# Two-layer bidirectional decay scan with gated low-rank and top-two expert layers

A Trainium2 kernel in raw Bass, and a series of changes to it. Each change is traced through the code, then its result is given.

The kernel takes four batches through two layers, each a forward and a backward decayed scan, a sigmoid gate and a feed-forward part: a gated low-rank layer first, then a top-two mixture of eight experts. Each engine has its own instruction stream, with a first turn, a loop over the two middle batches and a last turn; one turn overlaps layer 1 of batch `b`, layer 0 of batch `b + 1` and the experts of batch `b - 1`. VectorE runs the scans, gates and residuals, ScalarE the exponentials and logarithms, GpSimd the numerators and low-part splits, TensorE the products, and the sync engine the DMAs. Buffers such as `fd`, `fn`, `eu`, `sig`, `cond0`, `cond1`, `hs` and the PSUM tensors `acc`, `hb` and `mis` are reused across tiles and batches. Only counted semaphores order the engines, with `s_of(b, l, ct)` giving the running index of a tile.

## The inputs

The reference program's inputs, by name, type and shape:

~~~text
x: float32 [4, 512, 512]
fside_BxSxS_0: float32 [4, 512, 512]
cond_512: float32 [4, 128]
L0_cond_w: float32 [512]
L0_cond_u: float32 [512]
L0_ffn_W: float32 [512, 512]
L0_ffn_gate_w: float32 [8, 512]
L0_ffn_A: float32 [8, 16, 512]
L0_ffn_B: float32 [8, 512, 16]
L1_cond_w: float32 [512]
L1_cond_u: float32 [512]
L1_ffn_router_w: float32 [512, 8]
L1_ffn_Wa: float32 [8, 512, 128]
L1_ffn_Wb: float32 [8, 128, 512]
~~~

## The kernel

This version passes the check below.

~~~python
from contextlib import ExitStack
from math import log
import concourse.bass as bass
from concourse import mybir
F32 = mybir.dt.float32
F32R = mybir.dt.float32r
U32 = mybir.dt.uint32
ALU = mybir.AluOpType
ACT = mybir.ActivationFunctionType
AX = mybir.AxisListType
P = 128
B, T, C = 4, 512, 512
CT = C // P
TT = T // P
NE = 8
RANK0 = 16
ALPHA = 16.0
CLAMP = 30.0
DEN_MIN = 1e-8
X_MIN = -43.0
LN_TINY = 2.0 ** -63
NORM_MIN = 1e-12
SS_SCALE = 2.0 ** 20
SMALL = 10
def build(nc, xT, kT, cond, wu_dram, w_ffn0, gate0, lora_a, lora_b, router1, wa1, wb1, out,
          comb_dram):
    with ExitStack() as ctx:
        def sb(name, shape, dt=F32):
            return ctx.enter_context(nc.sbuf_tensor(name, shape, dt))
        def sem(name):
            return ctx.enter_context(nc.semaphore(name))
        x_sb = sb("x_sb", [P, B * CT * T])
        k_sb = sb("k_sb", [P, CT, T])
        cond0 = sb("cond0", [P, CT, T])
        cond1 = sb("cond1", [P, CT, T])
        cond1_hi = sb("cond1_hi", [P, CT, T], F32R)
        cond1_lo = sb("cond1_lo", [P, CT, T], F32R)
        wffn = sb("wffn", [P, CT, C])
        wgate = sb("wgate", [P, CT, NE])
        wrouter = sb("wrouter", [P, CT, NE])
        wlora_a = sb("wlora_a", [P, CT, P])
        wlora_b = sb("wlora_b", [P, C])
        wa_hi = sb("wa_hi", [P, NE, CT, P], F32R)
        wa_lo = sb("wa_lo", [P, NE, CT, P], F32R)
        wb_hi = sb("wb_hi", [P, NE, C], F32R)
        wb_lo = sb("wb_lo", [P, NE, C], F32R)
        eu = sb("eu", [P, CT, T])
        fd = sb("fd", [P, CT, T])
        fn = sb("fn", [P, CT, T])
        sig = sb("sig", [P, 2, T])
        lora_h = sb("lora_h", [P, T])
        ss = sb("ss", [P, T])
        combT = ss[0:NE, :]
        comb = sb("comb", [P, 4, T])
        hs = sb("hs", [P, 2, T])
        hs_hi = sb("hs_hi", [P, 2, T], F32R)
        hs_lo = sb("hs_lo", [P, 2, T], F32R)
        ident = sb("ident", [P, P])
        ones = sb("ones", [P, 2])
        iota = sb("iota", [P, TT, 2, NE])
        wu = sb("wu", [P, 2, 2, CT])
        dec = sb("dec", [P, B * 2 * CT])
        omd2 = sb("omd2", [P, B * 2 * CT])
        omd2_now = sb("omd2_now", [P, 2 * CT])
        gain_now = sb("gain_now", [P, 2])
        om = sb("om", [P, B * 2 * CT])
        tf = sb("tf", [P, B])
        half = sb("half", [P, B])
        ln_gain = sb("ln_gain", [P, B])
        lntiny = sb("lntiny", [P, 2])
        lg = sb("lg", [P, TT, NE])
        mx_ready = sb("mx_ready", [P, 1])
        mx = sb("mx", [P, TT, 8])
        mi = sb("mi", [P, TT, 8], U32)
        idxf = sb("idxf", [P, TT, 2])
        oh = sb("oh", [P, TT, 2, NE])
        dlt = sb("dlt", [P, TT])
        edl = sb("edl", [P, TT])
        den2 = sb("den2", [P, TT])
        rec2 = sb("rec2", [P, TT])
        wp = sb("wp", [P, TT, 2])
        cw = sb("cw", [P, TT, NE])
        rn = sb("rn", [P, TT])
        acc = ctx.enter_context(nc.psum_tensor("acc", [P, 4, T], F32))
        hb = ctx.enter_context(nc.psum_tensor("hb", [P, 3, T], F32))
        mis = ctx.enter_context(nc.psum_tensor("mis", [P, T], F32))
        lgp = [mis[:, 0:32].rearrange("p (t e) -> p t e", t=TT), mis[:, 32:64].rearrange("p (t e) -> p t e", t=TT)]
        ssp = mis[:, 64:64 + TT]
        stage = x_sb[:, 2 * CT * T:4 * CT * T]
        cond_bc = comb[:, 0, :]
        x_in, c_in, wu_in, wf_in, wg_in = sem("x_in"), sem("c_in"), sem("wu_in"), sem("wf_in"), sem("wg_in")
        raw_in = sem("raw_in")
        k_in = [sem(f"k_in{i}") for i in range(CT)]
        comb_in = [sem(f"comb_in{i}") for i in range(4)]
        comb_out, y_out = sem("comb_out"), sem("y_out")
        consts_done, setup_v, setup_a, decay_done, now_done = (sem(n) for n in ("consts_done", "setup_v", "setup_a", "decay_done", "now_done"))
        kc_done, fwd_done, bwd_done, den_done, ratio_done = (sem(n) for n in ("kc_done", "fwd_done", "bwd_done", "den_done", "ratio_done"))
        exp_done, scaled_done, lnd_done, y_done = (sem(n) for n in ("exp_done", "scaled_done", "lnd_done", "y_done"))
        ekv_done, g_done, num_done = sem("ekv_done"), sem("g_done"), sem("num_done")
        xc_done, sig_exp, sig_ln, sig_done, cond_done = (sem(n) for n in ("xc_done", "sig_exp", "sig_ln", "sig_done", "cond_done"))
        sq_steps, ss_done = sem("sq_steps"), sem("ss_done")
        logits_done, small, edl_done, cw_done = sem("logits_done"), sem("small"), sem("edl_done"), sem("cw_done")
        lnss_done, ssmax_done, rn_done = sem("lnss_done"), sem("ssmax_done"), sem("rn_done")
        lorah_done, wrep_done, wrep_evac, lorah_used = sem("lorah_done"), sem("wrep_done"), sem("wrep_evac"), sem("lorah_used")
        ffn0_done, acc_read, ct_done, ct_evac = sem("ffn0_done"), sem("acc_read"), sem("ct_done"), sem("ct_evac")
        h_done, hs_done, hi_done, lo_done, exp_out_done = (sem(n) for n in ("h_done", "hs_done", "hi_done", "lo_done", "exp_out_done"))
        ffn1_done = sem("ffn1_done")
        c1hi_done, c1lo_done = sem("c1hi_done"), sem("c1lo_done")
        whi_done, wlo_done = sem("whi_done"), sem("wlo_done")
        block = ctx.enter_context(nc.Block())
        def s_of(b, l, ct):
            return b * 8 + (4 * l + ct)
        def x_tile(b, ct):
            if isinstance(b, int):
                return x_sb[:, (b * CT + ct) * T:(b * CT + ct + 1) * T]
            return x_sb[:, bass.ds(b * (CT * T) + ct * T, T)]
        def col(t, b, l, ct):
            if isinstance(b, int):
                i = b * 8 + l * 4 + ct
                return t[:, i:i + 1]
            return t[:, bass.ds(b * 8 + (l * 4 + ct), 1)]
        def isint(b, n):
            return isinstance(b, int) and b == n
        def isfirst(b):
            return isint(b, 0)
        def x1_count(b, o):
            return o + 1 if isfirst(b) else b * 8 + (o - 3)
        def y_count(f, o):
            return 8 * f + o + 5 if isint(f, B - 1) else f * 8 + (o + 9)
        FIRST_TILES = [(0, 0, ct) for ct in range(CT)]
        def tiles_of(b, last):
            own = [(b, 1, ct) for ct in range(CT)]
            return own if last else own + [(b + 1, 0, ct) for ct in range(CT)]
        def turns(eng, turn):
            turn(0, True, False)
            with eng.Fori(1, B - 1) as b:
                turn(b, False, False)
            turn(B - 1, False, True)
        @block.sync
        def _(sp):
            sp.dma_start(cond_bc, cond.partition_broadcast(P)).then_inc(c_in, 16)
            sp.dma_start(wu[:], wu_dram).then_inc(wu_in, 16)
            for ct in range(CT):
                sp.dma_start(k_sb[:, ct, :], kT[0, ct]).then_inc(k_in[ct], 16)
            sp.dma_start(x_sb[:, 0:CT * T], xT[0]).then_inc(x_in, 16)
            sp.dma_start(wgate[:], gate0).then_inc(wf_in, 16)
            sp.dma_start(wlora_a[:], lora_a).then_inc(wf_in, 16)
            sp.dma_start(wffn[:], w_ffn0).then_inc(wf_in, 16)
            sp.dma_start(wlora_b[:], lora_b).then_inc(wf_in, 16)
            sp.dma_start(wrouter[:], router1).then_inc(wf_in, 16)
            sp.wait_ge(x_in, 16)
            sp.dma_start(x_sb[:, CT * T:2 * CT * T], xT[1]).then_inc(x_in, 16)
            sp.dma_start(stage, wa1).then_inc(raw_in, 16)
            def turn(b, first, last):
                if first:
                    sp.wait_ge(wlo_done, 1)
                    sp.dma_start(stage, wb1).then_inc(raw_in, 16)
                else:
                    sp.wait_ge(ct_evac, b)
                    sp.dma_start(comb_dram, combT).then_inc(comb_out, 16)
                    sp.wait_ge(comb_out, b * 16)
                    comb_loads(b - 1, 0)
                if not last:
                    for ct in range(CT):
                        sp.wait_ge(g_done, s_of(b, 1, ct) + 1)
                        sp.dma_start(k_sb[:, ct, :], k_row(b + 1, ct)).then_inc(k_in[ct], 16)
                if first:
                    sp.wait_ge(wlo_done, 2)
                    for n in (2, 3):
                        sp.wait_ge(x_in, 16 * n)
                        sp.dma_start(x_sb[:, n * CT * T:(n + 1) * CT * T], xT[n]).then_inc(x_in, 16)
                else:
                    comb_loads(b - 1, 4)
                    store(b - 1)
            def k_row(b, ct):
                return kT[b, ct] if isinstance(b, int) else kT[bass.ds(b, 1), ct].rearrange("a p t -> (a p) t")
            def comb_loads(f, e0):
                for e in range(e0, e0 + 4):
                    if e >= 4:
                        sp.wait_ge(hs_done, f * 8 + (e - 3))
                    else:
                        sp.wait_ge(ffn1_done, f * 4)
                    sp.dma_start(comb[:, e % 4, :], comb_dram[e, :].partition_broadcast(P)).then_inc(comb_in[e % 4], 16)
            def store(f):
                for o in range(CT):
                    sp.wait_ge(acc_read, y_count(f, o))
                    dst = out[f, :, o, :] if isinstance(f, int) else out[bass.ds(f, 1), :, o, :].rearrange("a p t -> (a p) t")
                    sp.dma_start(dst, x_tile(f, o)).then_inc(y_out, 16)
            turns(sp, turn)
            sp.wait_ge(ct_evac, B)
            sp.dma_start(comb_dram, combT).then_inc(comb_out, 16)
            sp.wait_ge(comb_out, B * 16)
            comb_loads(B - 1, 0)
            comb_loads(B - 1, 4)
            store(B - 1)
            sp.wait_ge(y_out, 16 * B * CT)
        @block.vector
        def _(dve):
            V = nc.vector
            dve.wait_ge(c_in, 16)
            V.tensor_reduce(tf[:], cond_bc.rearrange("p (b d) -> p b d", b=B), AX.X, ALU.add).then_inc(setup_v, 1)
            V.memset(lntiny[:, 0:1], LN_TINY).then_inc(setup_v, 1)
            V.memset(lntiny[:, 1:2], 0.5 * log(SS_SCALE)).then_inc(setup_v, 1)
            dve.wait_ge(setup_a, 3)
            V.tensor_scalar(half[:], tf[:], 1.0, None, ALU.add).then_inc(setup_v, 1)
            dve.wait_ge(setup_v, 4)
            V.reciprocal(tf[:], half[:]).then_inc(setup_v, 1)
            dve.wait_ge(setup_v, 5)
            V.tensor_scalar(half[:], tf[:], 0.5, 0.5, ALU.mult, ALU.add).then_inc(setup_v, 1)
            V.tensor_scalar(ln_gain[:], tf[:], 0.2, 0.8, ALU.mult, ALU.add).then_inc(setup_v, 1)
            dve.wait_ge(setup_v, 6)
            base = wu[:, 0].rearrange("p l c -> p (l c)")
            for b in range(B):
                V.tensor_scalar(dec[:, b * 8:b * 8 + 8], base, half[:, b:b + 1], None, ALU.mult).then_inc(setup_v, 1)
            dve.wait_ge(setup_v, 11)
            V.tensor_scalar(om[:], dec[:], -1.0, 1.0, ALU.mult, ALU.add).then_inc(setup_v, 1)
            dve.wait_ge(setup_v, 12)
            V.scalar_tensor_tensor(omd2[:], dec[:], 1.0, om[:], ALU.add, ALU.mult).then_inc(decay_done, 1)
            dve.wait_ge(decay_done, 1)
            def cut(tile):
                b, l, ct = tile
                dve.wait_ge(k_in[ct], b * 16 + 16)
                if not (isfirst(b) and l == 0):
                    dve.wait_ge(ratio_done, s_of(b, l, ct) - 3)
                V.tensor_scalar(fd[:, ct, :], k_sb[:, ct, :], CLAMP, None, ALU.min).then_inc(kc_done, 1)
                V.tensor_scalar(eu[:, ct, :], k_sb[:, ct, :], wu[:, 1, l, ct:ct + 1], CLAMP, ALU.add, ALU.min).then_inc(kc_done, 1)
            def forward(tile):
                b, l, ct = tile
                d = col(dec, b, l, ct).broadcast_to([P, T])
                dve.wait_ge(ekv_done, s_of(b, l, ct) + 1)
                for f in (fd, fn):
                    V.tensor_tensor_scan(f[:, ct, :], d, f[:, ct, :], 0.0, ALU.mult, ALU.add).then_inc(fwd_done, 1)
            def backward(tile):
                b, l, ct = tile
                s = s_of(b, l, ct)
                d = col(dec, b, l, ct).broadcast_to([P, T - 1])
                for n, f in enumerate((fd, fn)):
                    dve.wait_ge(scaled_done, s * 2 + (n + 1))
                    back = f[:, ct, 0:T - 1][:, ::-1]
                    V.tensor_tensor_scan(back, d, back, f[:, ct, T - 1:T], ALU.mult, ALU.add).then_inc(bwd_done, 1)
                dve.wait_ge(bwd_done, s * 2 + 1)
                dve.wait_ge(exp_done, s * 2 + 2)
                V.tensor_tensor(fd[:, ct, :], fd[:, ct, :], eu[:, ct, :], ALU.add).then_inc(den_done, 1)
            def ratio(tile):
                b, l, ct = tile
                s = s_of(b, l, ct)
                dve.wait_ge(y_done, s + 1)
                dve.wait_ge(num_done, s + 1)
                if l == 1 and not isfirst(b):
                    dve.wait_ge(c1lo_done, b * 4 + (ct - 3))
                    dve.wait_ge(logits_done, b * 2)
                dst = cond1[:, ct, :] if l else fn[:, ct, :]
                V.scalar_tensor_tensor(dst, fd[:, ct, :], 1.0 / DEN_MIN, fn[:, ct, :], ALU.min, ALU.mult).then_inc(ratio_done, 1)
            def cut_x(b, l, ct):
                if l == 0:
                    dve.wait_ge(x_in, b * 16 + 16)
                else:
                    dve.wait_ge(acc_read, x1_count(b, ct))
                if not (isfirst(b) and l == 0 and ct < 2):
                    dve.wait_ge(cond_done, s_of(b, l, ct) - 1)
                V.tensor_scalar(sig[:, ct % 2, :], x_tile(b, ct), X_MIN, None, ALU.max).then_inc(xc_done, 1)
            def condition(b, l, ct):
                s, r2 = s_of(b, l, ct), ct % 2
                dve.wait_ge(sig_done, s + 1)
                dve.wait_ge(ratio_done, s + 1)
                if l == 0:
                    if not isfirst(b):
                        dve.wait_ge(ffn0_done, b * 4)
                    V.tensor_tensor(cond0[:, ct, :], fn[:, ct, :], sig[:, r2, :], ALU.mult).then_inc(cond_done, 1)
                else:
                    V.tensor_tensor(cond1[:, ct, :], cond1[:, ct, :], sig[:, r2, :], ALU.mult).then_inc(cond_done, 1)
            def top2(b, l):
                z = b * 2 + l
                n0 = z * SMALL
                def sync_to(n):
                    dve.wait_ge(small, n0 + n)
                dve.wait_ge(logits_done, z + 1)
                if l == 0:
                    V.tensor_copy(lg[:], lgp[0]).then_inc(small, 1)
                else:
                    dve.wait_ge(lnss_done, b + 1)
                    V.tensor_scalar(rn[:], rn[:], log(NORM_MIN ** 2 * SS_SCALE), None, ALU.max).then_inc(ssmax_done, 1)
                    dve.wait_ge(rn_done, b + 1)
                    V.tensor_tensor(lg[:], lgp[1], rn[:].unsqueeze(2).broadcast_to([P, TT, NE]), ALU.mult).then_inc(small, 1)
                sync_to(1)
                V.memset(mx_ready[:], 0.0)
                for t in range(TT):
                    last = V.max(mx[:, t, :], lg[:, t, :])
                last.then_inc(small, 1)
                sync_to(2)
                V.tensor_tensor(dlt[:], mx[:, :, 1], mx[:, :, 0], ALU.subtract).then_inc(small, 1)
                for t in range(TT):
                    last = V.max_index(mi[:, t, :], mx[:, t, :], lg[:, t, :])
                last.then_inc(small, 1)
                sync_to(4)
                V.tensor_copy(idxf[:], mi[:, :, 0:2]).then_inc(small, 1)
                dve.wait_ge(edl_done, z + 1)
                V.tensor_scalar(den2[:], edl[:], 1.0, None, ALU.add).then_inc(small, 1)
                sync_to(5)
                dve.wait_ge(consts_done, 3 + NE)
                V.tensor_tensor(oh[:], iota[:], idxf[:].unsqueeze(3).broadcast_to([P, TT, 2, NE]), ALU.is_equal).then_inc(small, 1)
                sync_to(6)
                V.reciprocal(rec2[:], den2[:]).then_inc(small, 1)
                sync_to(8)
                gain = ALPHA if l == 0 else 1.0
                V.tensor_scalar(wp[:, :, 0], rec2[:], gain, None, ALU.mult)
                V.scalar_tensor_tensor(wp[:, :, 1], edl[:], gain, rec2[:], ALU.mult, ALU.mult).then_inc(small, 1)
                sync_to(9)
                V.tensor_tensor(oh[:], oh[:], wp[:].unsqueeze(3).broadcast_to([P, TT, 2, NE]), ALU.mult).then_inc(small, 1)
                sync_to(10)
                if l == 0:
                    wide = (oh[:, :, j, :].unsqueeze(3).broadcast_to([P, TT, NE, RANK0]) for j in range(2))
                    V.tensor_tensor(lora_h[:].rearrange("p (t e r) -> p t e r", t=TT, e=NE), *wide, ALU.add).then_inc(cw_done, 1)
                else:
                    V.tensor_tensor(cw[:], oh[:, :, 0, :], oh[:, :, 1, :], ALU.add).then_inc(cw_done, 1)
            def weigh_lora(b):
                dve.wait_ge(lorah_done, b + 1)
                dve.wait_ge(wrep_evac, b + 1)
                V.tensor_tensor(lora_h[:], hb[:, 0, :], lora_h[:], ALU.mult).then_inc(lorah_used, 1)
            def residual0(b):
                for o in range(CT):
                    dve.wait_ge(ffn0_done, b * 4 + (o + 1))
                    V.tensor_tensor(x_tile(b, o), acc[:, o, :], x_tile(b, o), ALU.add).then_inc(acc_read, 1)
            def weigh(f, e):
                n = f * 8 + e
                dve.wait_ge(h_done, n + 1)
                dve.wait_ge(comb_in[e % 4], f * 32 + (e // 4 * 16 + 16))
                if e >= 2:
                    dve.wait_ge(lo_done, n - 1)
                else:
                    dve.wait_ge(ffn1_done, f * 4)
                V.tensor_tensor(hs[:, e % 2, :], hb[:, e % 3, :], comb[:, e % 4, :], ALU.mult).then_inc(hs_done, 1)
            def residual1(f):
                for o in range(CT):
                    dve.wait_ge(ffn1_done, f * 4 + (o + 1))
                    V.tensor_tensor(x_tile(f, o), acc[:, o, :], x_tile(f, o), ALU.add).then_inc(acc_read, 1)
            def finish(tile):
                ratio(tile)
                if tile[1] == 0:
                    condition(*tile)
            def tick(n, tiles, finished=False):
                if 0 <= n + 1 < len(tiles):
                    cut(tiles[n + 1])
                if 0 <= n - 1 < len(tiles) and tiles[n - 1][1] == 0:
                    cut_x(*tiles[n - 1])
                if 0 <= n < len(tiles):
                    forward(tiles[n])
                if 0 <= n - 1 < len(tiles):
                    backward(tiles[n - 1])
                if 0 <= n - 2 < len(tiles) and not finished:
                    finish(tiles[n - 2])
            for n in range(-1, CT + 2):
                tick(n, FIRST_TILES)
            def turn(b, first, last):
                tiles = tiles_of(b, last)
                tick(-1, tiles)
                top2(b, 0)
                tick(0, tiles)
                tick(1, tiles)
                weigh_lora(b)
                tick(2, tiles)
                tick(3, tiles)
                residual0(b)
                cut_x(b, 1, 0)
                cut_x(b, 1, 1)
                tick(4, tiles)
                if not first:
                    weigh(b - 1, 0)
                condition(b, 1, 0)
                condition(b, 1, 1)
                cut_x(b, 1, 2)
                cut_x(b, 1, 3)
                if not first:
                    weigh(b - 1, 1)
                condition(b, 1, 2)
                finish(tiles[3])
                condition(b, 1, 3)
                tick(5, tiles, finished=True)
                for n in range(6, CT + CT + 2):
                    if not first:
                        weigh(b - 1, n - 4)
                    tick(n, tiles)
                if not first:
                    weigh(b - 1, 6)
                    weigh(b - 1, 7)
                    residual1(b - 1)
                top2(b, 1)
            turns(dve, turn)
            for e in range(NE):
                weigh(B - 1, e)
            residual1(B - 1)
        @block.scalar
        def _(act):
            A = nc.scalar.activation
            act.wait_ge(wu_in, 16)
            A(wu[:, 0], wu[:, 0], ACT.Exp).then_inc(setup_a, 1)
            act.wait_ge(setup_a, 1)
            A(wu[:, 0], wu[:, 0], ACT.Exp, scale=-1.0).then_inc(setup_a, 1)
            act.wait_ge(setup_v, 1)
            A(tf[:], tf[:], ACT.Exp, scale=-1.0).then_inc(setup_a, 1)
            def exps(tile):
                b, l, ct = tile
                for n, buf in enumerate((fd, eu)):
                    act.wait_ge(kc_done, s_of(b, l, ct) * 2 + (n + 1))
                    A(buf[:, ct, :], buf[:, ct, :], ACT.Exp).then_inc(exp_done, 1)
            def scale_of(b, l, ct):
                if isinstance(b, int):
                    return col(omd2, b, l, ct)
                return omd2_now[:, (1 - l) * CT + ct:(1 - l) * CT + ct + 1]
            def fetch_now(b):
                A(omd2_now[:], omd2[:, bass.ds(b * 8 + CT, 2 * CT)], ACT.Copy).then_inc(now_done, 1)
                A(gain_now[:], ln_gain[:, bass.ds(b, 2)], ACT.Copy).then_inc(now_done, 1)
                act.wait_ge(now_done, b * 2)
            def scale(tile):
                b, l, ct = tile
                for n, f in enumerate((fd, fn)):
                    act.wait_ge(fwd_done, s_of(b, l, ct) * 2 + (n + 1))
                    A(f[:, ct, 0:T - 1], f[:, ct, 0:T - 1], ACT.Copy, scale=scale_of(b, l, ct)).then_inc(scaled_done, 1)
            def log_den(tile):
                b, l, ct = tile
                act.wait_ge(den_done, s_of(b, l, ct) + 1)
                A(fd[:, ct, :], fd[:, ct, :], ACT.Ln, bias=lntiny[:, 0:1]).then_inc(lnd_done, 1)
            def inverse_den(tile):
                b, l, ct = tile
                act.wait_ge(lnd_done, s_of(b, l, ct) + 1)
                A(fd[:, ct, :], fd[:, ct, :], ACT.Exp, scale=-1.0).then_inc(y_done, 1)
            def sigmoid(tile, step):
                b, l, ct = tile
                s, buf = s_of(b, l, ct), sig[:, ct % 2, :]
                if step == 0:
                    act.wait_ge(xc_done, s + 1)
                    A(buf, buf, ACT.Exp, scale=-1.0).then_inc(sig_exp, 1)
                elif step == 1:
                    act.wait_ge(sig_exp, s + 1)
                    A(buf, buf, ACT.Ln, bias=1.0).then_inc(sig_ln, 1)
                else:
                    act.wait_ge(sig_ln, s + 1)
                    gain = ln_gain[:, b:b + 1] if isinstance(b, int) else gain_now[:, 1 - l:2 - l]
                    A(buf, buf, ACT.Exp, scale=-1.0, bias=gain).then_inc(sig_done, 1)
            def tick(n, tiles):
                if 0 <= n + 1 < len(tiles):
                    exps(tiles[n + 1])
                with_sig = 0 <= n - 1 < len(tiles) and tiles[n - 1][1] == 0
                if with_sig:
                    sigmoid(tiles[n - 1], 0)
                if 0 <= n < len(tiles):
                    scale(tiles[n])
                if with_sig:
                    sigmoid(tiles[n - 1], 1)
                if 0 <= n - 1 < len(tiles):
                    log_den(tiles[n - 1])
                if with_sig:
                    sigmoid(tiles[n - 1], 2)
                if 0 <= n - 1 < len(tiles):
                    inverse_den(tiles[n - 1])
            def edl_step(b, l):
                act.wait_ge(small, (b * 2 + l) * SMALL + 3)
                A(edl[:], dlt[:], ACT.Exp).then_inc(edl_done, 1)
            def split_hi(f, ct):
                if not isfirst(f):
                    act.wait_ge(h_done, f * 8)
                else:
                    act.wait_ge(cond_done, 8)
                A(cond1_hi[:, ct, :], cond1[:, ct, :], ACT.Copy).then_inc(c1hi_done, 1)
            def hi_part(f, e):
                n = f * 8 + e
                act.wait_ge(hs_done, n + 1)
                if e >= 2:
                    act.wait_ge(exp_out_done, f * 7 + (e - 1))
                elif not isfirst(f):
                    act.wait_ge(ffn1_done, f * 4)
                A(hs_hi[:, e % 2, :], hs[:, e % 2, :], ACT.Copy).then_inc(hi_done, 1)
            def gates1(b):
                act.wait_ge(logits_done, b * 2 + 2)
                A(rn[:], ssp, ACT.Ln, scale=SS_SCALE, bias=lntiny[:, 0:1]).then_inc(lnss_done, 1)
                act.wait_ge(ssmax_done, b + 1)
                A(rn[:], rn[:], ACT.Exp, scale=-0.5, bias=lntiny[:, 1:2]).then_inc(rn_done, 1)
                edl_step(b, 1)
            def evac_combT(f):
                act.wait_ge(ct_done, f + 1)
                A(combT, hb[0:NE, 2, :], ACT.Copy).then_inc(ct_evac, 1)
            def weights_hi(which, c):
                act.wait_ge(raw_in, 16 * (which + 1))
                hi = (wa_hi[:].rearrange("p e k r -> p (e k r)"), wb_hi[:].rearrange("p e o -> p (e o)"))[which]
                A(hi[:, c * 1024:(c + 1) * 1024], stage[:, c * 1024:(c + 1) * 1024], ACT.Copy).then_inc(whi_done, 1)
            act.wait_ge(setup_v, 7)
            A(ln_gain[:], ln_gain[:], ACT.Ln).then_inc(setup_a, 1)
            act.wait_ge(setup_a, 4)
            act.wait_ge(decay_done, 1)
            for n in range(-1, CT + 2):
                tick(n, FIRST_TILES)
            def turn(b, first, last):
                tiles = tiles_of(b, last)
                if not first and not last:
                    fetch_now(b)
                tick(-1, tiles)
                edl_step(b, 0)
                if not first:
                    for ct in range(CT):
                        split_hi(b - 1, ct)
                tick(0, tiles)
                if not first:
                    evac_combT(b - 1)
                else:
                    for c in range(4):
                        weights_hi(0, c)
                tick(1, tiles)
                act.wait_ge(wrep_done, b + 1)
                A(lora_h[:], hb[:, 1, :], ACT.Copy).then_inc(wrep_evac, 1)
                tick(2, tiles)
                tick(3, tiles)
                for step in range(3):
                    for ct in range(2):
                        sigmoid((b, 1, ct), step)
                tick(4, tiles)
                if not first:
                    hi_part(b - 1, 0)
                for step in range(3):
                    for ct in range(2, 4):
                        sigmoid((b, 1, ct), step)
                if not first:
                    hi_part(b - 1, 1)
                tick(5, tiles)
                for n in range(6, CT + CT + 2):
                    if not first:
                        hi_part(b - 1, n - 4)
                    tick(n, tiles)
                    if first:
                        weights_hi(1, n - 6)
                if not first:
                    hi_part(b - 1, 6)
                    hi_part(b - 1, 7)
                gates1(b)
            turns(act, turn)
            for ct in range(CT):
                split_hi(B - 1, ct)
            evac_combT(B - 1)
            for e in range(NE):
                hi_part(B - 1, e)
        @block.gpsimd
        def _(pool):
            G = nc.gpsimd
            G.memset(ident[:], 0.0).then_inc(consts_done, 1)
            pool.wait_ge(consts_done, 1)
            G.affine_select(out=ident[:], in_=ident[:], compare_op=ALU.not_equal, fill=1.0, base=0,
                            pattern=[[-1, P]], channel_multiplier=1).then_inc(consts_done, 1)
            G.memset(ones[:], 1.0).then_inc(consts_done, 1)
            for e in range(NE):
                G.memset(iota[:, :, :, e:e + 1], float(e)).then_inc(consts_done, 1)
            def ekv_step(tile):
                b, l, ct = tile
                pool.wait_ge(exp_done, s_of(b, l, ct) * 2 + 1)
                G.tensor_tensor(fn[:, ct, :], fd[:, ct, :], k_sb[:, ct, :], ALU.mult).then_inc(ekv_done, 1)
            def numerator(tile):
                b, l, ct = tile
                s = s_of(b, l, ct)
                pool.wait_ge(den_done, s + 1)
                G.tensor_tensor(eu[:, ct, :], eu[:, ct, :], k_sb[:, ct, :], ALU.mult).then_inc(g_done, 1)
                pool.wait_ge(g_done, s + 1)
                pool.wait_ge(bwd_done, s * 2 + 2)
                G.tensor_tensor(fn[:, ct, :], fn[:, ct, :], eu[:, ct, :], ALU.add).then_inc(num_done, 1)
            def tick(n, tiles):
                if 0 <= n + 1 < len(tiles):
                    ekv_step(tiles[n + 1])
                if 0 <= n - 1 < len(tiles):
                    numerator(tiles[n - 1])
            def split_lo(f, ct):
                pool.wait_ge(c1hi_done, f * 4 + (ct + 1))
                G.tensor_tensor(cond1_lo[:, ct, :], cond1[:, ct, :], cond1_hi[:, ct, :].bitcast(F32), ALU.subtract).then_inc(c1lo_done, 1)
            def lo_part(f, e):
                n = f * 8 + e
                pool.wait_ge(hi_done, n + 1)
                G.tensor_tensor(hs_lo[:, e % 2, :], hs[:, e % 2, :], hs_hi[:, e % 2, :].bitcast(F32), ALU.subtract).then_inc(lo_done, 1)
            def squares(b, ct):
                pool.wait_ge(cond_done, s_of(b, 1, ct) + 1)
                n0 = b * 6
                if ct == 0:
                    if not isfirst(b):
                        pool.wait_ge(comb_out, b * 16)
                    G.tensor_tensor(ss[:], cond1[:, 0, :], cond1[:, 0, :], ALU.mult).then_inc(sq_steps, 1)
                    return
                if ct > 1:
                    pool.wait_ge(sq_steps, n0 + (2 * ct - 1))
                G.tensor_tensor(lora_h[:], cond1[:, ct, :], cond1[:, ct, :], ALU.mult).then_inc(sq_steps, 1)
                pool.wait_ge(sq_steps, n0 + 2 * ct)
                G.tensor_tensor(ss[:], ss[:], lora_h[:], ALU.add).then_inc(ss_done if ct == CT - 1 else sq_steps, 1)
            def weights_lo(which, c):
                pool.wait_ge(whi_done, which * 4 + c + 1)
                hi, lo = ((wa_hi, wa_lo), (wb_hi, wb_lo))[which]
                how = ("p e k r -> p (e k r)", "p e o -> p (e o)")[which]
                part = slice(c * 1024, (c + 1) * 1024)
                last = G.tensor_tensor(lo[:].rearrange(how)[:, part], stage[:, part],
                                       hi[:].rearrange(how)[:, part].bitcast(F32), ALU.subtract)
                if c == 3:
                    last.then_inc(wlo_done, 1)
            for n in range(-1, CT + 2):
                tick(n, FIRST_TILES)
            def turn(b, first, last):
                tiles = tiles_of(b, last)
                tick(-1, tiles)
                if not first:
                    split_lo(b - 1, 0)
                    split_lo(b - 1, 1)
                else:
                    weights_lo(0, 0)
                tick(0, tiles)
                if not first:
                    split_lo(b - 1, 2)
                else:
                    weights_lo(0, 1)
                tick(1, tiles)
                if not first:
                    split_lo(b - 1, 3)
                else:
                    weights_lo(0, 2)
                tick(2, tiles)
                if first:
                    weights_lo(0, 3)
                tick(3, tiles)
                tick(4, tiles)
                if not first:
                    lo_part(b - 1, 0)
                squares(b, 0)
                squares(b, 1)
                if not first:
                    lo_part(b - 1, 1)
                squares(b, 2)
                squares(b, 3)
                tick(5, tiles)
                for n in range(6, CT + CT + 2):
                    if not first:
                        lo_part(b - 1, n - 4)
                    tick(n, tiles)
                    if first:
                        weights_lo(1, n - 6)
                if not first:
                    lo_part(b - 1, 6)
                    lo_part(b - 1, 7)
            turns(pool, turn)
            for ct in range(CT):
                split_lo(B - 1, ct)
            for e in range(NE):
                lo_part(B - 1, e)
        @block.tensor
        def _(pe):
            MM = nc.tensor.matmul
            pe.wait_ge(wf_in, 16 * 5)
            pe.wait_ge(consts_done, 3 + NE)
            def gate0(b):
                pe.wait_ge(cond_done, s_of(b, 0, CT - 1) + 1)
                for k in range(CT):
                    mm = MM(hb[:, 0, :], wlora_a[:, k, :], cond0[:, k, :], start=k == 0, stop=k == CT - 1)
                mm.then_inc(lorah_done, 1)
                if not isfirst(b):
                    pe.wait_ge(small, b * 2 * SMALL - SMALL + 1)
                for t in range(TT):
                    for k in range(CT):
                        mm = MM(lgp[0][:, t, :], cond0[:, k, t * P:(t + 1) * P], wgate[:, k, :], start=k == 0, stop=k == CT - 1)
                mm.then_inc(logits_done, 1)
            def turn_comb(f):
                pe.wait_ge(cw_done, f * 2 + 2)
                for t in range(TT):
                    mm = MM(hb[0:NE, 2, t * P:(t + 1) * P], cw[:, t, :], ident[:], start=True, stop=True)
                mm.then_inc(ct_done, 1)
            def ffn0(b, first):
                for o in range(CT):
                    if o == 1:
                        pe.wait_ge(cw_done, b * 2 + 1)
                        for t in range(TT):
                            mm = MM(hb[:, 1, t * P:(t + 1) * P], lora_h[:, t * P:(t + 1) * P], ident[:], start=True, stop=True)
                        mm.then_inc(wrep_done, 1)
                    if not first:
                        pe.wait_ge(acc_read, b * 8 + (o - 7))
                    for k in range(CT):
                        MM(acc[:, o, :], wffn[:, k, o * P:(o + 1) * P], cond0[:, k, :], start=k == 0, stop=False)
                pe.wait_ge(lorah_used, b + 1)
                for o in range(CT):
                    MM(acc[:, o, :], wlora_b[:, o * P:(o + 1) * P], lora_h[:], start=False, stop=True).then_inc(ffn0_done, 1)
            def hidden(f, e):
                if e == 2:
                    pe.wait_ge(ct_evac, f + 1)
                n = 0
                for k in range(CT):
                    for w, c in ((wa_hi, cond1_hi), (wa_hi, cond1_lo), (wa_lo, cond1_hi)):
                        mm = MM(hb[:, e % 3, :], w[:, e, k, :], c[:, k, :], start=n == 0, stop=n == 3 * CT - 1)
                        n += 1
                mm.then_inc(h_done, 1)
            def expert_out(f, e):
                pe.wait_ge(lo_done, f * 8 + (e + 1))
                for o in range(CT):
                    if e == 0:
                        pe.wait_ge(acc_read, y_count(f - 1, o) if isint(f, B - 1) else x1_count(f + 1, o))
                    for n, (w, h) in enumerate(((wb_hi, hs_hi), (wb_hi, hs_lo), (wb_lo, hs_hi))):
                        mm = MM(acc[:, o, :], w[:, e, o * P:(o + 1) * P], h[:, e % 2, :], start=e == 0 and n == 0,
                                stop=e == NE - 1 and n == 2)
                    if e == NE - 1:
                        mm.then_inc(ffn1_done, 1)
                if e < NE - 1:
                    mm.then_inc(exp_out_done, 1)
            def ffn1(f):
                pe.wait_ge(c1lo_done, f * 4 + 4)
                if isinstance(f, int) and f == 0:
                    pe.wait_ge(wlo_done, 2)
                hidden(f, 0)
                hidden(f, 1)
                for e in range(NE):
                    if e + 2 < NE:
                        hidden(f, e + 2)
                    expert_out(f, e)
            def router1_step(b):
                pe.wait_ge(ss_done, b + 1)
                for t in range(TT):
                    for k in range(CT):
                        MM(lgp[1][:, t, :], cond1[:, k, t * P:(t + 1) * P], wrouter[:, k, :], start=k == 0, stop=k == CT - 1)
                for t in range(TT):
                    mm = MM(ssp[:, t:t + 1], ss[:, t * P:(t + 1) * P], ones[:, 0:1], start=True, stop=True)
                mm.then_inc(logits_done, 1)
            def turn(b, first, last):
                gate0(b)
                if not first:
                    turn_comb(b - 1)
                ffn0(b, first)
                if not first:
                    ffn1(b - 1)
                router1_step(b)
            turns(pe, turn)
            turn_comb(B - 1)
            ffn1(B - 1)
_SHAPES = {
    "xT": (B, P, CT, T), "kT": (B, CT, P, T), "cond": (1, B * P), "wu": (P, 2, 2, CT), "w_ffn0": (P, CT, C),
    "gate0": (P, CT, NE), "lora_a": (P, CT, P), "lora_b": (P, C), "router1": (P, CT, NE),
    "wa1": (P, NE * CT * P), "wb1": (P, NE * C),
}
def kernel(x, fside_BxSxS_0, cond_512, L0_cond_w, L0_cond_u, L0_ffn_W, L0_ffn_gate_w, L0_ffn_A, L0_ffn_B,
           L1_cond_w, L1_cond_u, L1_ffn_router_w, L1_ffn_Wa, L1_ffn_Wb):
    import numpy as np
    import concourse.bacc as bacc
    from concourse.bass_utils import run_bass_kernel_spmd
    def rows(w):
        return np.asarray(w).reshape(CT, P, -1).transpose(1, 0, 2)
    x, k = np.asarray(x), np.asarray(fside_BxSxS_0)
    wu = np.stack([np.asarray(a).reshape(CT, P) for a in (L0_cond_w, L1_cond_w, L0_cond_u, L1_cond_u)])
    data = {
        "xT": x.reshape(B, T, CT, P).transpose(0, 3, 2, 1),
        "kT": k.reshape(B, T, CT, P).transpose(0, 2, 3, 1),
        "cond": np.asarray(cond_512).reshape(1, B * P),
        "wu": wu.reshape(2, 2, CT, P).transpose(3, 0, 1, 2),
        "w_ffn0": rows(np.asarray(L0_ffn_W).T),
        "gate0": rows(np.asarray(L0_ffn_gate_w).T),
        "lora_a": rows(np.asarray(L0_ffn_A).reshape(P, C).T),
        "lora_b": np.asarray(L0_ffn_B).transpose(0, 2, 1).reshape(P, C),
        "router1": rows(L1_ffn_router_w),
        "wa1": np.asarray(L1_ffn_Wa).reshape(NE, CT, P, P).transpose(2, 0, 1, 3).reshape(P, -1),
        "wb1": np.asarray(L1_ffn_Wb).transpose(1, 0, 2).reshape(P, -1),
    }
    nc = bacc.Bacc("TRN2", target_bir_lowering=False, num_devices=1)
    arrays, args = {}, []
    for name, shape in _SHAPES.items():
        arrays[name + "_dram"] = np.ascontiguousarray(data[name])
        args.append(nc.dram_tensor(name + "_dram", shape, F32, kind="ExternalInput").ap())
    out = nc.dram_tensor("out_dram", (B, P, CT, T), F32, kind="ExternalOutput").ap()
    scratch = nc.dram_tensor("comb_dram", (NE, T), F32).ap()
    build(nc, *args, out, scratch)
    r = run_bass_kernel_spmd(nc, [arrays], core_ids=[0])
    got = np.asarray(r.results[0]["out_dram"])
    return np.ascontiguousarray(got.transpose(0, 3, 2, 1)).reshape(B, T, C)
~~~

## The check

Each version is built for the chip and then run in the instruction-level simulator with its race detector on. The run must end, and the outputs must be finite and agree with the reference within bounds. A version can fail by a data race (a PSUM bank conflict among them), a semaphore race, a deadlock, NaN or inf, wrong values, a read of memory that it has not written, or a refusal by the build. The simulator fills memory that was never written with NaN and refuses most reads of bytes that still belong to an earlier tile.

## Change 1, to the kernel above

~~~diff
--- before.py
+++ after.py
@@ -491,8 +491,6 @@
                 tick(n, FIRST_TILES)
             def turn(b, first, last):
                 tiles = tiles_of(b, last)
-                if not first and not last:
-                    fetch_now(b)
                 tick(-1, tiles)
                 edl_step(b, 0)
                 if not first:
@@ -648,15 +646,13 @@
             pe.wait_ge(consts_done, 3 + NE)
             def gate0(b):
                 pe.wait_ge(cond_done, s_of(b, 0, CT - 1) + 1)
-                for k in range(CT):
-                    mm = MM(hb[:, 0, :], wlora_a[:, k, :], cond0[:, k, :], start=k == 0, stop=k == CT - 1)
-                mm.then_inc(lorah_done, 1)
-                if not isfirst(b):
-                    pe.wait_ge(small, b * 2 * SMALL - SMALL + 1)
                 for t in range(TT):
                     for k in range(CT):
                         mm = MM(lgp[0][:, t, :], cond0[:, k, t * P:(t + 1) * P], wgate[:, k, :], start=k == 0, stop=k == CT - 1)
                 mm.then_inc(logits_done, 1)
+                for k in range(CT):
+                    mm = MM(hb[:, 0, :], wlora_a[:, k, :], cond0[:, k, :], start=k == 0, stop=k == CT - 1)
+                mm.then_inc(lorah_done, 1)
             def turn_comb(f):
                 pe.wait_ge(cw_done, f * 2 + 2)
                 for t in range(TT):
~~~

The call of `fetch_now` is removed, and `gate0` issues the logits before the `hb[:, 0, :]` matmuls, without its wait on `small`. Two things are to be checked: whether the matmuls into `lgp[0]` come after the previous turn's reads of `lgp[1]` in the same bank `mis`, and whether `omd2_now` and `gain_now` hold the turn's values when `scale` and `sigmoid` read them.

`mis` is 512 fp32 per partition, 2 KiB, one bank: `lgp[0]` takes columns 0 to 31, `lgp[1]` 32 to 63, `ssp` 64 to 67. In batch 0, `router1_step` raises `logits_done` to 2. That releases `A(rn[:], ssp, ACT.Ln, scale=SS_SCALE, bias=lntiny[:, 0:1])` on ScalarE, and VectorE's read of `lgp[1]` follows `rn_done`.

TensorE goes straight on to `gate0(1)`, whose one wait is `cond_done` at `s_of(1, 0, 3) + 1` = 12. VectorE reaches 12 in `tick(9)` of turn 0, ahead of `top2(0, 1)`. The count therefore says nothing about either read, and the matmul into `lgp[0]` can run while ScalarE reads `ssp`. The Trainium skill's page "PSUM — Partial Sum Buffer" makes any two engines in one bank and quadrant a collision, disjoint columns included.

`omd2_now` and `gain_now` are a second fault, since loop turns read them unfilled. It is met later: the first such `scale` stands behind `edl_step(b, 0)`, which waits for `small` 23, and `top2(1, 0)` gets there only after `gate0(1)` has written its logits.

Verdict: it fails with a data race.

Result: the version failed with a data race.

~~~text
PsumBankConflict: PSUM bank conflict (core 0): PE WRITE(mis) and the earlier Activation READ(mis) both use PSUM bank 7, partitions 0-31, and nothing orders them: the earlier instruction is Activation instruction #123 and engine PE is only synchronized with Activation instructions through #120. Two engines may not access one 2048-byte PSUM bank within the same 32-partition quadrant at the same time, reads included and whether or not their bytes overlap (here partitions 0-127 on Activation and 0-127 on PE): the bank is one single-ported RAM per partition and the hardware does not arbitrate. On trn2 the NEFF runs to completion and NRT reports TRAINIUM_NC_ERROR_TYPE_PSUM_COLLISION (NRT_EXEC_COMPLETED_WITH_ERR, code 1004), a colliding read can return corrupted data and a colliding Activation or DVE write is mostly dropped; measured for every pairing of a PE write, an Activation read or write and a DVE read or write in one block, clean across quadrants and across banks. Order the two with a semaphore wait, or put them on different banks. (neuron-cc's scheduler fences such pairs, in a pass concourse does not run; Tile serializes the accesses to each PSUM bank.)
[cut]
~~~

## Change 2, to the kernel above

This one passes the check and is taken as given; a later change starts from it.

~~~diff
--- before.py
+++ after.py
@@ -457,10 +457,8 @@
                 act.wait_ge(small, (b * 2 + l) * SMALL + 3)
                 A(edl[:], dlt[:], ACT.Exp).then_inc(edl_done, 1)
             def split_hi(f, ct):
-                if not isfirst(f):
-                    act.wait_ge(h_done, f * 8)
-                else:
-                    act.wait_ge(cond_done, 8)
+                act.wait_ge(acc_read, f * 8 + 4)
+                act.wait_ge(cond_done, s_of(f, 1, ct) + 1)
                 A(cond1_hi[:, ct, :], cond1[:, ct, :], ACT.Copy).then_inc(c1hi_done, 1)
             def hi_part(f, e):
                 n = f * 8 + e
~~~

## Change 3, on top of change 2

~~~diff
--- before.py
+++ after.py
@@ -179,7 +179,7 @@
                     if e >= 4:
                         sp.wait_ge(hs_done, f * 8 + (e - 3))
                     else:
-                        sp.wait_ge(ffn1_done, f * 4)
+                        sp.wait_ge(acc_read, f * 8 + 4)
                     sp.dma_start(comb[:, e % 4, :], comb_dram[e, :].partition_broadcast(P)).then_inc(comb_in[e % 4], 16)
             def store(f):
                 for o in range(CT):
@@ -328,7 +328,7 @@
                 if e >= 2:
                     dve.wait_ge(lo_done, n - 1)
                 else:
-                    dve.wait_ge(ffn1_done, f * 4)
+                    dve.wait_ge(acc_read, f * 8 + 4)
                 V.tensor_tensor(hs[:, e % 2, :], hb[:, e % 3, :], comb[:, e % 4, :], ALU.mult).then_inc(hs_done, 1)
             def residual1(f):
                 for o in range(CT):
@@ -392,6 +392,7 @@
         @block.scalar
         def _(act):
             A = nc.scalar.activation
+            nc.scalar.preload_act_table_set("natural_log_exp_and_others")
             act.wait_ge(wu_in, 16)
             A(wu[:, 0], wu[:, 0], ACT.Exp).then_inc(setup_a, 1)
             act.wait_ge(setup_a, 1)
@@ -465,8 +466,8 @@
                 act.wait_ge(hs_done, n + 1)
                 if e >= 2:
                     act.wait_ge(exp_out_done, f * 7 + (e - 1))
-                elif not isfirst(f):
-                    act.wait_ge(ffn1_done, f * 4)
+                else:
+                    act.wait_ge(acc_read, f * 8 + 4)
                 A(hs_hi[:, e % 2, :], hs[:, e % 2, :], ACT.Copy).then_inc(hi_done, 1)
             def gates1(b):
                 act.wait_ge(logits_done, b * 2 + 2)
~~~

Three waits on `ffn1_done`, in `comb_loads`, `weigh` and `hi_part`, become waits on `acc_read`, and an activation table set is preloaded. Two things are to be checked: whether `acc_read` at `f * 8 + 4` implies that the previous batch's readers of `comb`, `hs` and `hs_hi` have finished, and whether the build accepts the preload with a set covering `Exp`, `Ln` and `Copy`.

`acc_read` grows by four in the order `residual0(0)`, `residual0(1)`, `residual1(0)`, `residual0(2)`, `residual1(1)`, `residual0(3)`, `residual1(2)`, `residual1(3)`. For `f` = 1, 2, 3 the count `f * 8 + 4` is 12, 20, 28, the last increment of `residual1(f - 1)`, which itself waited for `ffn1_done` at `f * 4`. `expert_out(f - 1, 7)` raises that count after its wait on `lo_done`. So every `lo_part`, `hi_part` and `weigh` of batch `f - 1` is done with `hs`, `hs_hi` and `comb`, and the matmuls on `hs_hi`, which complete in order, are done as well. For `f` = 0 the count is 4, from `residual0(0)`.

VectorE waits on its own semaphore in `weigh`, so the increments must stand earlier in its stream. Before `weigh(f, 0)` they total 8, 16, 24 and 28 for `f` = 0 to 3, against needs of 4, 12, 20 and 28. The sync engine's wait stands behind `ct_evac`, and ScalarE's behind `hs_done`, both raised after that count is met, so neither blocks.

The preload names `natural_log_exp_and_others`, a shipped set that holds `exp` and `ln`, with copy present in every set. ScalarE uses only `Exp`, `Ln` and `Copy`, so each activation finds its entry, and the load writes no tensor.

Verdict: it passes the check.

Result: the version passed the check.

## Change 4, to the kernel above

~~~diff
--- before.py
+++ after.py
@@ -657,6 +657,9 @@
                     for k in range(CT):
                         mm = MM(lgp[0][:, t, :], cond0[:, k, t * P:(t + 1) * P], wgate[:, k, :], start=k == 0, stop=k == CT - 1)
                 mm.then_inc(logits_done, 1)
+                for k in range(CT):
+                    mm = MM(hb[:, 0, :], wlora_a[:, k, :], cond0[:, k, :], start=k == 0, stop=k == CT - 1)
+                mm.then_inc(lorah_done, 1)
             def turn_comb(f):
                 pe.wait_ge(cw_done, f * 2 + 2)
                 for t in range(TT):
~~~

`gate0` issues the `wlora_a` matmuls into `hb[:, 0, :]` a second time after the logits, with a second increment of `lorah_done`. Two things are to be checked: whether the second group has finished before `weigh_lora` reads `hb[:, 0, :]`, and whether the wait for `lorah_done` at `b + 1` remains sufficient, together with `wrep_evac`, when the semaphore rises by two per turn.

`weigh_lora(b)` reads `hb[:, 0, :]` after `dve.wait_ge(lorah_done, b + 1)` and `dve.wait_ge(wrep_evac, b + 1)`. ScalarE raises `wrep_evac` once per turn, after waiting for `wrep_done` at `b + 1`. TensorE attaches that increment to the last `hb[:, 1, ...]` matmul of `ffn0(b)`, issued after the whole of `gate0(b)`. Matmuls complete in program order, so `wrep_evac` at `b + 1` means that the second group has landed, and VectorE cannot meet TensorE in that bank. The previous turn's readers are also past: `ffn0(b - 1)` waited for `lorah_used` at `b`, and `expert_out(b - 2, 7)`, where there is one, waited for the `lo_done` that follows the last `weigh`.

`lorah_done` now reaches 2, 4, 6 and 8, against waits for 1, 2, 3 and 4. In turn 1 the wait for 2 is met by turn 0 alone, so it orders nothing there, and `wrep_evac`, still one per turn, carries the order in every turn.

The value is unchanged. The second group sets `start=k == 0`, so it overwrites instead of adding, and its operands are the same: `condition(b + 1, 0, ct)` waits for `ffn0_done` at `(b + 1) * 4` before refilling `cond0`.

Verdict: it passes the check.

Result: the version passed the check.
